# A change to a kernel

A Trainium2 kernel in Tile. Each change is traced through the code before it is run; then its result is given, and at the end why.

## The inputs

From the reference program:

~~~python
kernel_name = 'mk_gps_d2_gnn_r8_627e7e'
~~~

The reference program's inputs, by name, type and shape:

~~~text
x: float32 [1250, 512]
src: int32 [40000]
dst: int32 [40000]
edge_attr_64: float32 [40000, 64]
L0_gnn_W_l: float32 [512, 512]
L0_gnn_b_l: float32 [512]
L0_gnn_W_r: float32 [512, 512]
L0_gnn_gamma: float32 [512]
L0_gnn_beta: float32 [512]
L0_mix_W_qk: float32 [1024, 512]
L0_ffn_attn_norm_w: float32 [512]
L0_ffn_wq: float32 [512, 512]
L0_ffn_wk: float32 [512, 512]
L0_ffn_wv: float32 [512, 512]
L0_ffn_wo: float32 [512, 512]
L0_ffn_ffn_norm_w: float32 [512]
L0_ffn_router_w: float32 [512, 8]
L0_ffn_w1: float32 [8, 512, 2048]
L0_ffn_w2: float32 [8, 2048, 512]
L1_gnn_u: float32 [1, 16]
L1_gnn_W1: float32 [576, 1024]
L1_gnn_b1: float32 [1024]
L1_gnn_W2: float32 [1024, 512]
L1_gnn_b2: float32 [512]
L1_mix_w_qkv: float32 [512, 1536]
L1_mix_proj_mat: float32 [8, 64, 64]
L1_mix_w_proj: float32 [512, 512]
L1_mix_b_proj: float32 [512]
L1_ffn_router_w: float32 [512, 8]
L1_ffn_w1: float32 [8, 512, 256]
L1_ffn_b1: float32 [8, 256]
L1_ffn_w2: float32 [8, 256, 512]
L1_ffn_b2: float32 [8, 512]
~~~

## The kernel

This version passes the check below. Parts that the changes do not touch are left out, as marked.

~~~python
import contextlib
import numpy as np
import concourse.bass as bass
import concourse.tile as tile
from concourse import mybir
F32 = mybir.dt.float32
F32R = mybir.dt.float32r
F16 = mybir.dt.float16
BF16 = mybir.dt.bfloat16
I32 = mybir.dt.int32
U32 = mybir.dt.uint32
AF = mybir.ActivationFunctionType
OP = mybir.AluOpType
AX = mybir.AxisListType
PSUM = bass.MemoryType.PSUM
DRAM = bass.MemoryType.DRAM
IND = bass.IndirectOffsetOnAxis
P = 125
NT = 10
N = P * NT
D = 512
KB = D // 128
CH = ((0, 500), (500, 500), (1000, 250))
NE = 40000
EG = 80
EJ = 4
EW = 38
EH = 8
# ... lines 29 to 34 stand in the diff
    def __init__(self, tc, I, out, caps0, caps1, upto=99, dump=None):
        self.tc, self.nc, self.I, self.out = tc, tc.nc, I, out
        self.caps0, self.caps1 = caps0, caps1
        self.upto, self.dump = upto, dump or {}
        self.n = 0
    def pool(self, name, bufs=1, side=None, space=None):
        kw = {} if space is None else {"space": space}
        if side is not None:
            kw["side"] = side
        if space is not DRAM:
            kw["reuse_waits"] = "tile"
        return self.tc.tile_pool(name=name, bufs=bufs, **kw)
    def nm(self, s):
        self.n += 1
        return f"{s}_{self.n}"
    def split(self, hi, lo, src, hi_eng="act", lo_eng="dve"):
        nc = self.nc
        if hi_eng == "act":
            nc.scalar.activation(hi, src, AF.Copy)
        elif hi_eng == "dve":
            nc.vector.tensor_copy(hi, src)
        else:
            nc.gpsimd.tensor_copy(hi, src)
        e = nc.vector if lo_eng == "dve" else nc.gpsimd
        e.tensor_tensor(lo, src, hi.bitcast(F32), op=OP.subtract)
    def rsqrt(self, pool, v, scale, eps, w, tag=""):
        nc, p = self.nc, v.shape[0]
        t = lambda s, d=F32: pool.tile([128, w], d, tag="rs" + tag + s, name=self.nm("rs" + s))[:p]
        a, m, r, x, y = t("a"), t("m", I32), t("r", I32), t("x"), t("y")
        nc.vector.tensor_scalar(a, v, scale, eps, op0=OP.mult, op1=OP.add)
        nc.vector.tensor_scalar(m, a.bitcast(I32), 1, None, op0=OP.logical_shift_right)
        nc.vector.tensor_scalar(r, m, -1, 0x5F3759DF, op0=OP.mult, op1=OP.add)
        cur = r.bitcast(F32)
        for k in range(3):
            nxt = t(f"n{k}")
            nc.vector.tensor_tensor(x, cur, cur, op=OP.mult)
            nc.vector.scalar_tensor_tensor(y, x, -0.5, a, op0=OP.mult, op1=OP.mult)
            nc.vector.scalar_tensor_tensor(nxt, y, 1.5, cur, op0=OP.add, op1=OP.mult)
            cur = nxt
        return cur
    def load_w(self, raw_pool, pool, src, m, tag, dma=None, lo_eng="dve", hi_eng="act", kb=KB, raw_tag="wraw"):
        nc = self.nc
        hi = pool.tile([128, kb, m], F32R, tag=tag + "h", name=self.nm(tag + "h"))
        lo = pool.tile([128, kb, m], F32R, tag=tag + "l", name=self.nm(tag + "l"))
        for k in range(kb):
            raw = raw_pool.tile([128, m], F32, tag=raw_tag, name=self.nm(raw_tag))
            (dma or nc.sync).dma_start(raw, src[:, k, :])
            self.split(hi[:, k, :], lo[:, k, :], raw, lo_eng=lo_eng, hi_eng=hi_eng)
        return hi, lo
    def mm3(self, out, terms, start=True, stop=True):
        nc = self.nc
        seq = []
        for (ah, al), (bh, bl) in terms:
            seq += [(ah, bh), (ah, bl), (al, bh)]
        for i, (a, b) in enumerate(seq):
            nc.tensor.matmul(out, a, b, start=start and i == 0, stop=stop and i == len(seq) - 1)
# ... lines 91 to 93 left out
    def emit(self):
        nc, tc = self.nc, self.tc
        with contextlib.ExitStack() as es:
            self.const = es.enter_context(self.pool("const"))
            self.dram = es.enter_context(self.pool("dram", space=DRAM))
            c = self.const
            self.ident = c.tile([128, 128], F32, name="ident")
            nc.sync.dma_start(self.ident, self.I["ident"])
            C = self.C = {}
# ... lines 103 to 106 left out
            self.rdeg = self.dram.tile([1, N], F32, name="rdeg")
            self.B = self.dram.tile([EH * N, D + 4], F32, name="B")
            self.layer0()
    def layer0(self):
# ... lines 111 to 116 stand in the diff
                right = contextlib.ExitStack()
                pN = right.enter_context(self.pool("l0n", side="right"))
                self.xN = (pN.tile([P, NT, D], F32R, name="xNh"), pN.tile([P, NT, D], F32R, name="xNl"))
                pA = right.enter_context(self.pool("l0a", side="right"))
                self.A = pA.tile([P, N * NT], F16, name="A")
                self.front(pA)
                pM = e2.enter_context(self.pool("l0m"))
# ... lines 124 to 140 stand in the diff
            if "x2" in self.dump:
                nc.sync.dma_start(self.dump["x2"], self.acc)
            self.refill(self.B, max(self.caps1))
            self.edge_general()
            self.layer1()
    def edges(self, pA, one, wk, ps):
        nc, tc, I, ident = self.nc, self.tc, self.I, self.ident
# ... lines 148 to 150 left out
        tmp = ep.enter_context(self.pool("fre", side="right"))
        t = lambda s, w=P * EJ: tmp.tile([EG, w], F32, name="e" + s)
        sf, df, sh, sl, dr, ky, st = t("sf"), t("df"), t("sh"), t("sl"), t("dr"), t("ky"), t("st", 4)
# ... lines 154 to 159 left out
        nc.vector.tensor_reduce(st[:, 0:1], df, AX.X, OP.min)
        nc.vector.tensor_reduce(st[:, 1:2], df, AX.X, OP.max)
        nc.vector.tensor_scalar(st[:, 0:1], st[:, 0:1], float(N - EW), None, op0=OP.min)
        nc.vector.tensor_tensor(st[:, 2:3], st[:, 1:2], st[:, 0:1], op=OP.subtract)
        nc.vector.tensor_scalar(st[:, 3:4], st[:, 0:1], float(NT), None, op0=OP.mult)
        nc.vector.tensor_scalar(dr, df, st[:, 0:1], None, op0=OP.subtract)
        nc.vector.tensor_scalar(sh, sf, 1.0 / P, -62.0 / P, op0=OP.mult, op1=OP.add)
        nc.vector.tensor_scalar(sh, sh, MAGIC, None, op0=OP.add)
        nc.vector.tensor_scalar(sh, sh, MAGIC, None, op0=OP.subtract)
        nc.vector.scalar_tensor_tensor(sl, sh, -float(P), sf, op0=OP.mult, op1=OP.add)
        nc.vector.scalar_tensor_tensor(ky, dr, float(NT), sh, op0=OP.mult, op1=OP.add)
# ... lines 171 to 173 left out
        self.drd = self.dram.tile([P, EJ * EG], F32, name="drd")
# ... lines 175 to 177 left out
        for v, dst in ((ky, kyT), (sl, slT), (dr, drT)):
            pt = ps.tile([P, EJ, EG], F32, tag="mm", name=self.nm("pe"))
# ... lines 180 to 191 left out
        def group(g, psh):
# ... lines 193 to 200 left out
            with tc.issue_after(adds[-3].ins) if len(adds) > 2 else contextlib.nullcontext():
                at = nc.vector.value_load(base10[:, g:g + 1], min_val=0, max_val=(N - EW) * NT)
# ... lines 203 to 205 left out
    def front(self, pA):
        nc, tc, I = self.nc, self.tc, self.I
        A, ident, xT, xN = self.A, self.ident, self.xT, self.xN
        es = contextlib.ExitStack()
        one = es.enter_context(self.pool("fr1", bufs=1))
        wk = es.enter_context(self.pool("frw", bufs=2))
# ... lines 212 to 218 left out
        ph = contextlib.ExitStack()
        ph1 = [ph.enter_context(self.pool("frk", bufs=2)), ph.enter_context(self.pool("frk1"))]
        mv = one.tile([P, NT, 2], F32, name="mv")
        x = {}
        def norm(h):
            for i in range(5 * h, 5 * h + 5):
                x[i] = wk.tile([P, D], F32, tag="x", bufs=5, name=self.nm("x"))
                nc.sync.dma_start(x[i], I["x"][i * P:(i + 1) * P, :])
                s6 = wk.tile([P, 6], F32, tag="s6", name=self.nm("s6"))
                nc.vector.bn_stats(s6, x[i])
                nc.vector.bn_aggr(mv[:, i, :], s6)
            r = self.rsqrt(wk, mv[:, 5 * h:5 * h + 5, 1], 1.0, 1e-5, 5)
            for k in range(5):
                i = 5 * h + k
                xn = ph1[0].tile([P, D], F32, tag="xn", bufs=3, name=self.nm("xn"))
                nc.vector.tensor_scalar(xn, x[i], mv[:, i, 0:1], r[:, k:k + 1], op0=OP.subtract, op1=OP.mult)
                self.split(xN[0][:, i, :], xN[1][:, i, :], xn)
                pt = psm.tile([128, KB, P], F32, tag="mm", name=self.nm("tp"))
                for kb in range(KB):
                    nc.tensor.transpose(pt[:, kb, :], xn[:, kb * 128:(kb + 1) * 128], ident[:P, :P])
                s = slice(i * P, (i + 1) * P)
                self.split(xT[0][:, :, s], xT[1][:, :, s], pt)
# ... lines 241 to 247 left out
        W = {}
# ... lines 249 to 251 left out
        def mixk(i):
# ... lines 253 to 258 left out
            kh = ph1[0].tile([P, D], F32R, tag="kh", name=self.nm("kh"))
            kl = ph1[0].tile([P, D], F32R, tag="kl", name=self.nm("kl"))
# ... lines 261 to 268 left out
        def kvout():
            ps1 = psm.tile([128, KB, 2], F32, tag="mm", name="ksum")
# ... lines 271 to 313 left out
        def turn():
            ph.close()
            ph1[:] = [None, es.enter_context(self.pool("frq1"))]
            weights("q")
# ... lines 318 to 329 left out
    def neighbours(self, pA, mT):
        nc, tc, I = self.nc, self.tc, self.I
        A, xN = self.A, self.xN
        Av = A.rearrange("p (d s) -> p s d", s=NT)
        with contextlib.ExitStack() as es:
# ... lines 335 to 337 left out
            ps = es.enter_context(self.pool("psa", bufs=4, space=PSUM))
# ... lines 339 to 372 left out
    def general(self, mT, flag):
        nc, tc = self.nc, self.tc
        rv = nc.values_load(flag, min_val=0, max_val=1)
        BK, NB = 250, 8
        with contextlib.ExitStack() as es:
# ... lines 378 to 380 left out
            ps = es.enter_context(self.pool("psge", space=PSUM))
# ... lines 382 to 392 left out
            W = BK * NB // NT
            acc = one.tile([P, W, NT], F32, name="gacc")
            rd = one.tile([128, W], F32, name="grd")
            for o in list(range(0, N - W, W)) + [N - W]:
# ... lines 397 to 420 left out
                nc.scalar.dma_start(self.rdeg[:, o:o + W], rd[0:1, :])
                for m in range(KB):
                    w = slice(m * 128, (m + 1) * 128)
                    pt = ps.tile([128, W], F32, tag="m", name="gpm")
                    for k in range(2):
                        for s in range(NT):
                            nc.tensor.matmul(pt, self.xN[k].bitcast(F32)[:, s, w], acc[:, :, s],
                                             start=k == 0 and s == 0, stop=k == 1 and s == NT - 1)
                    a32 = wk.tile([128, W], F32, name="ga32")
                    nc.vector.tensor_tensor(a32, pt, rd, op=OP.mult)
                    self.split(mT[0][:, m, o:o + W], mT[1][:, m, o:o + W], a32)
    def gnn0(self, mT, hT):
        nc, tc, I, xT, ident = self.nc, self.tc, self.I, self.xT, self.ident
        with contextlib.ExitStack() as es:
            one = es.enter_context(self.pool("g01"))
            wk = es.enter_context(self.pool("g0w", bufs=2))
            ps = es.enter_context(self.pool("psg", bufs=4, space=PSUM))
            vec = one.tile([128, 3, KB], F32, name="gvec")
            nc.sync.dma_start(vec, I["gnn0v"])
            Wl = self.load_w(wk, one, I["wl"], D, "wl")
            Wr = self.load_w(wk, one, I["wr"], D, "wr")
            for m in range(KB):
                w = slice(m * 128, (m + 1) * 128)
                st = wk.tile([128, 3, 6], F32, tag="bst", name=self.nm("bst"))
                for c, (o, n) in enumerate(CH):
                    pt = ps.tile([128, 500], F32, tag="g", name=self.nm("g"))[:, :n]
                    self.mm3(pt, [((Y[0][:, kb, w], Y[1][:, kb, w]), (X[0][:, kb, o:o + n], X[1][:, kb, o:o + n]))
                                  for Y, X in ((Wr, xT), (Wl, mT)) for kb in range(KB)])
                    h = hT[:, m, o:o + n]
                    nc.scalar.activation(h, pt, AF.Relu, bias=vec[:, 0, m:m + 1])
                    nc.vector.bn_stats(st[:, c, :], h)
                mv = wk.tile([128, 2], F32, tag="bmv", name=self.nm("bmv"))
                nc.vector.bn_aggr(mv, st)
                r = self.rsqrt(wk, mv[:, 1:2], 1.0, 1e-5, 1)
                g = wk.tile([128, 2], F32, tag="bg", name=self.nm("bg"))
                nc.vector.tensor_tensor(g[:, 0:1], r, vec[:, 1, m:m + 1], op=OP.mult)
                nc.vector.tensor_tensor(g[:, 1:2], mv[:, 0:1], g[:, 0:1], op=OP.mult)
                nc.vector.tensor_tensor(g[:, 1:2], vec[:, 2, m:m + 1], g[:, 1:2], op=OP.subtract)
# ... lines 459 to 471 stand in the diff
            for o in range(0, NT, 2):
                ids = range(o, min(o + 2, NT))
# ... lines 474 to 480 stand in the diff
                        nc.tensor.transpose(pt[:, m * 128:(m + 1) * 128], hT[:, m, rows], ident)
                    nc.vector.tensor_tensor(r, pt, r, op=OP.add)
                    nc.sync.dma_start(acc[rows, :], r)
                    if "x1" in self.dump:
                        nc.sync.dma_start(self.dump["x1"][rows, :], r)
                    s6 = wk.tile([P, 6], F32, tag="s6", name=self.nm("s6"))
                    nc.vector.bn_stats(s6, r)
                    nc.vector.bn_aggr(mv[:, i, :], s6)
                    xs[i] = r
                rs = self.rsqrt(wk, mv[:, o:o + k, 1], 1.0, 1e-5, k)
                v = wk.tile([P, 2, 2], F32, tag="v", name=self.nm("v"))
                nc.vector.tensor_tensor(v[:, 0, :k], rs, rs, op=OP.mult)
                nc.vector.tensor_tensor(v[:, 0, :k], v[:, 0, :k], mv[:, o:o + k, 1], op=OP.mult)
# ... lines 494 to 502 stand in the diff
                        nc.tensor.transpose(pt[:, (i - o) * P:(i - o + 1) * P], ts[i][:, kb * 128:(kb + 1) * 128], ident[:P, :P])
                    h, l = (U[q][kb // 2][:, kb % 2, o * P:(o + k) * P] for q in range(2))
# ... lines 505 to 541 stand in the diff
                nc.vector.tensor_tensor(b[:, :, :X], pt[:, :4, X:], bc(cs[:, 1, i, :X], X), op=OP.mult)
                nc.vector.tensor_tensor(b[:, :, X:], pt[:, :4, :X], bc(cs[:, 1, i, X:], X), op=OP.mult)
                v = d["v"]
                for h in range(2):
# ... lines 546 to 562 stand in the diff
                mx = wk.tile([P, 10], F32, tag="mx", bufs=6, name=self.nm("mx"))
                for c, o in enumerate(range(0, n, CW)):
# ... lines 565 to 574 stand in the diff
                if k > 1:
                    nc.vector.tensor_reduce(mx[:, 3:4], mx[:, :k], AX.X, OP.max)
# ... lines 577 to 583 stand in the diff
                    nc.vector.tensor_reduce(mx[:, 8:9], mx[:, 5:5 + k], AX.X, OP.add)
                nc.vector.reciprocal(mx[:, 9:10], mx[:, 8:9] if k > 1 else mx[:, 5:6])
                return p, mx[:, 9:10]
# ... lines 587 to 598 stand in the diff
                            if full or not (a == 1 and b == 0):
                                u = (j + a) % 4 * P
                                nc.tensor.transpose(tp[:, a, b, :], ps[b][(j + a) // 4][:, u:u + P], ident[:P, :P])
                    if full:
                        self.split(ph, pl, tp)
                    else:
                        nc.gpsimd.memset(ph.bitcast(F32)[:, 1, 0, :], 0.0)
                        nc.gpsimd.memset(pl.bitcast(F32)[:, 1, 0, :], 0.0)
                        self.split(ph[:, 0], pl[:, 0], tp[:, 0])
                        self.split(ph[:, 1, 1], pl[:, 1, 1], tp[:, 1, 1])
                    for a in range(2):
                        for k, x in enumerate((ph, pl)):
                            nc.tensor.matmul(o, v[:, j + a, h, :], x[:, a].rearrange("p b c -> p (b c)"),
                                             start=j == 0 and a == 0 and k == 0, stop=j == last and a == 1 and k == 1)
                nc.scalar.activation(acc[main, :], o[other, :], AF.Copy)
                nc.vector.tensor_tensor(acc[main, :], o[main, :], acc[main, :], op=OP.add)
            def finish(hp, q, acc, rs):
# ... lines 616 to 645 stand in the diff
            nxt = first(0)
# ... lines 647 to 687 stand in the diff
        with self.pool("fill") as p:
            z = p.tile([116, D + 4], F32, name="z")
            nc.gpsimd.memset(z[:, :D], 0.0)
            nc.gpsimd.memset(z[:, D:], FAR)
            for e in range(EH):
                r = -(-most // 116)
                dst = self.B[e * N:e * N + 116 * r, :].rearrange("(p r) d -> p r d", r=r)
                nc.scalar.dma_start(dst, z.unsqueeze(1).to_broadcast([116, r, D + 4]))
    def refill(self, rows, most):
        nc = self.nc
        with self.pool("fill2") as p:
            z = p.tile([116, 4], F32, name="z2")
            nc.gpsimd.memset(z, FAR)
            for e in range(EH):
                r = -(-most // 116)
                dst = self.B[e * N:e * N + 116 * r, D:].rearrange("(p r) d -> p r d", r=r)
                nc.scalar.dma_start(dst, z.unsqueeze(1).to_broadcast([116, r, 4]))
    def moe(self, rt, caps, w1, w2, nf, fb, gelu, dst, bias=None, side=None):
        nc, tc, ident = self.nc, self.tc, self.ident
        CM = max(caps)
        _, ers = nc.values_load_multi_w_load_instructions(rt.erI, engines=[mybir.EngineType.SP], min_val=0, max_val=EH - 1)
        with contextlib.ExitStack() as es:
            wk = es.enter_context(self.pool("mow", bufs=2))
            psY = es.enter_context(self.pool("psY", space=PSUM))
            psH = es.enter_context(self.pool("psH", bufs=2, space=PSUM))
            psT = es.enter_context(self.pool("psX", bufs=2, space=PSUM))
            def piece(src, er, f, shape, name):
                raw = wk.tile([128, fb * D], F32, tag="raw", bufs=3, name=self.nm("raw"))
                nc.sync.dma_start(raw, src[bass.ds(er * nf + f, 1)].rearrange("o p x -> (o p) x"))
                p = [wk.tile([128, fb * D], F32R, tag="w" + h, bufs=3, name=self.nm(name + h)) for h in "hl"]
                self.split(p[0], p[1], raw)
                return [q.rearrange("p (a b) -> p a b", a=shape) for q in p]
            E = {}
            fillers = side(wk, psT) if side else []
            def take(r):
                er, cap = ers[r], caps[r]
                d = E[r] = dict(ts=[(o, min(128, cap - o)) for o in range(0, cap, 128)], gates=[], mine=[])
                X = d["X"] = [wk.tile([128, KB, CM], F32R, tag="x" + h, name=self.nm("x" + h)) for h in "hl"]
                for o, n in d["ts"]:
                    xr = wk.tile([128, D + 4], F32, tag="xr", bufs=4, name=self.nm("xr"))
                    nc.sync.dma_start(xr[:n], self.B[bass.ds(er * N + o, n), :])
                    tp = psT.tile([128, KB, 128], F32, tag="t", name=self.nm("xt"))
# ... lines 730 to 744 left out
            def hidden(r, f):
                d, cap, X = E[r], caps[r], E[r]["X"]
                A = piece(w1, ers[r], f, KB, "w1")
                d["w2"] = d.get("w2", {})
                d["w2"][f] = piece(w2, ers[r], f, fb, "w2")
                hT = [wk.tile([128, fb, CM], F32R, tag="h" + h, name=self.nm("h" + h)) for h in "hl"]
# ... lines 751 to 779 left out
            def give(r):
                d = E.pop(r)
                for (o, n), (gt, tk) in zip(d["ts"], d["gates"]):
                    tp = psT.tile([128, D], F32, tag="t", name=self.nm("yt"))
# ... lines 784 to 811 left out
    def overflow(self, rt, caps, w1, w2, nf, fb, gelu, dst, bias):
        nc, tc, C, ident = self.nc, self.tc, self.C, self.ident
        rv = nc.values_load(rt.flag, min_val=0, max_val=1)
        K = -(-(N - min(caps)) // P)
        with contextlib.ExitStack() as es:
# ... lines 817 to 819 left out
            ps = es.enter_context(self.pool("psov", bufs=2, space=PSUM))
# ... lines 821 to 827 left out
            want, at, on = (one.tile(W3, F32, name="ov" + s) for s in ("w", "a", "o"))
# ... lines 829 to 838 left out
            load = lambda t, w, engines, top: nc.values_load(flat(t)[:, bass.ds(w, 1)], engines=engines, min_val=0, max_val=top)
            with tc.For_i(0, EH * K, K) as ek:
# ... lines 841 to 846 left out
                with tc.For_i(0, K, 1) as k:
                    with tc.If(load(onI, ek + k, mybir.ALL_ENGINES, 1) > 0):
# ... lines 849 to 865 left out
                        uT = one.tile([128, KB, P], F32, name="ovu")
                        tp = ps.tile([128, KB, P], F32, tag="t", name="ovt")
# ... lines 868 to 872 left out
                        for f in range(nf):
# ... lines 874 to 877 left out
                            for q in range(fb):
                                ph = ps.tile([128, P], F32, tag="h", name="ovhp")
# ... lines 880 to 901 left out
    def edge_sums(self, wk, ps):
        nc, tc, I = self.nc, self.tc, self.I
# ... lines 904 to 912 left out
        def group(g):
            k = g % 2
            if k == 0:
                raw = wk.tile([P, 2 * EJ, 64], F32, tag="er", bufs=2, name=self.nm("er"))
# ... lines 917 to 924 left out
            with tc.issue_after(adds[-3].ins) if len(adds) > 2 else contextlib.nullcontext():
                at = nc.vector.value_load(self.baseI[:, g:g + 1], min_val=0, max_val=N - EW)
# ... lines 927 to 930 left out
        nc, tc, I, sT = self.nc, self.tc, self.I, self.sT
# ... lines 932 to 967 left out
    def layer1(self):
        nc, tc, I, ident, acc = self.nc, self.tc, self.I, self.ident, self.acc
        with contextlib.ExitStack() as es:
# ... lines 971 to 980 left out
            raw = lambda: wk.tile([128, D], F32, tag="raw", name=n_("raw"))
# ... lines 982 to 1013 left out
            S = [big.tile([128, N], F32R, name="S" + s) for s in "hl"]
            for o, n in CH:
                rd = wk.tile([128, 500], F32, tag="xs", bufs=4, name=n_("rd"))[:, :n]
# ... lines 1017 to 1031 left out
                    xs[i] = wk.tile([P, D], F32, tag="xs", bufs=4, name=n_("xs"))
# ... lines 1033 to 1104 left out
                    r = wk.tile([P, D], F32, tag="xs", bufs=4, name=n_("xs"))
# ... lines 1106 to 1110 left out
            rt = self.rt1 = Router(self, 1, I["rw1"])
            for c, (o, n) in enumerate(CH):
# ... lines 1113 to 1121 left out
                for b in range(o // P, (o + n) // P, 2):
# ... lines 1123 to 1144 left out
                        x3 = xs[i] = wk.tile([P, D], F32, tag="xs", bufs=4, name=n_("xs"))
# ... lines 1146 to 1153 left out
                    rs = self.rsqrt(wk, mv2[:, :, 1], 1.0, 1e-5, 2)
                    for i in (b, b + 1):
# ... lines 1156 to 1159 left out
                        uT = [so[:, k] for k in range(2)]
                        rt.tile(i, row, uT, wk, pst, psm, "m")
            rt.ranks(self.caps1, wk, psm, "m")
        self.moe(rt, self.caps1, I["moe1w1"], I["moe1w2"], 1, 2, AF.Gelu_apprx_tanh, self.out, bias=I["moe1b"])
class Router:
    def __init__(self, g, k, rw):
        nc, c, name = g.nc, g.const, f"r{k}"
        self.g, self.k = g, k
        t = lambda s, shape, d=F32: c.tile(shape, d, tag="rt" + s, name=name + s)
        self.w = [t("w" + s, [128, KB, EH], F32R) for s in "hl"]
        raw = t("raw", [128, KB, EH])
        nc.sync.dma_start(raw, rw)
        g.split(self.w[0], self.w[1], raw)
        self.acc = [t(f"acc{k}", [P, EH], BF16) for k in range(2)]
# ... lines 1174 to 1180 left out
    def tile(self, i, row, uT, wk, psT, ps1, pg="o"):
        g, nc, C = self.g, self.g.nc, self.g.C
        tp = psT.tile([128, KB, P], F32, tag="t", name=g.nm("rtp"))
        for kb in range(KB):
            nc.tensor.transpose(tp[:, kb, :], row[:, kb * 128:(kb + 1) * 128], g.ident[:P, :P])
        g.split(uT[0], uT[1], tp)
        pl = ps1.tile([P, EH], F32, tag=pg, name=g.nm("lg"))
        g.mm3(pl, [((uT[0][:, kb, :], uT[1][:, kb, :]), (self.w[0][:, kb, :], self.w[1][:, kb, :])) for kb in range(KB)])
        t = lambda s, shape, d=F32: wk.tile(shape, d, tag="r" + s, bufs=2, name=g.nm("r" + s))
        lg, m8, i8 = t("lg", [P, EH]), t("m8", [P, EH]), t("i8", [P, EH], U32)
        nc.vector.tensor_copy(lg, pl)
        nc.vector.max(m8, lg)
        nc.vector.max_index(i8, m8, lg)
        ix, gt, at, ri = t("ix", [P, 2]), t("gt", [P, 2]), t("at", [P, 2]), t("ri", [P, 2], I32)
        nc.vector.tensor_copy(ix, i8[:, :2])
        oh = t("oh", [P, 2, EH])
        nc.vector.tensor_tensor(oh, C["iota"][:P, :EH].unsqueeze(1).to_broadcast([P, 2, EH]),
                                ix.unsqueeze(2).to_broadcast([P, 2, EH]), op=OP.is_equal)
        sel = t("sel", [P, EH], BF16)
        nc.vector.tensor_tensor(sel, oh[:, 0, :], oh[:, 1, :], op=OP.add)
        pp = ps1.tile([P, EH], F32, tag=pg, name=g.nm("pp"))
        old, new = self.acc[i % 2], self.acc[(i + 1) % 2]
        nc.tensor.matmul(pp, C["tri"], sel, start=True, stop=False)
        nc.tensor.matmul(pp, C["one"][:, :P], old, start=False, stop=True)
        nc.vector.tensor_tensor(new, old, sel, op=OP.add)
        nc.vector.tensor_tensor(oh, oh, pp.unsqueeze(1).to_broadcast([P, 2, EH]), op=OP.mult)
        nc.vector.tensor_reduce(at, oh, AX.X, OP.add)
        nc.vector.scalar_tensor_tensor(ri, ix, float(N), at, op0=OP.mult, op1=OP.add)
        e2 = t("e2", [P, 2])
        nc.vector.tensor_tensor(e2[:, 0:1], m8[:, 1:2], m8[:, 0:1], op=OP.subtract)
        nc.scalar.activation(e2[:, 0:1], e2[:, 0:1], AF.Exp)
        nc.vector.tensor_scalar(e2[:, 1:2], e2[:, 0:1], 1.0, None, op0=OP.add)
        nc.vector.reciprocal(gt[:, 0:1], e2[:, 1:2])
        nc.vector.tensor_tensor(gt[:, 1:2], e2[:, 0:1], gt[:, 0:1], op=OP.mult)
        nc.gpsimd.tensor_copy(row[:, D:D + 1], C["tok"][:, i:i + 1])
        nc.gpsimd.tensor_copy(row[:, D + 1:D + 3], gt)
        nc.gpsimd.tensor_copy(row[:, D + 3:D + 4], ix[:, 0:1])
        for k in range(2):
            s = nc.gpsimd.indirect_dma_start(out=g.B[:, :], out_offset=IND(ap=ri[:, k:k + 1], axis=0), in_=row,
                                             in_offset=None)
            for q in self.scat:
                g.tc.declare_no_dep(s.ins, q.ins, reason="each row goes to a place of its own")
            self.scat.append(s)
    def ranks(self, caps, wk, ps1, pg="o"):
        g, nc, C = self.g, self.g.nc, self.g.C
        t = lambda s, shape: wk.tile(shape, F32, tag="k" + s, bufs=1, name=g.nm("k" + s))
        pc = ps1.tile([128, EH], F32, tag=pg, name=g.nm("pc"))
        nc.tensor.matmul(pc, C["one"], self.acc[NT % 2], start=True, stop=True)
        key, cm, cr = t("key", [128, EH]), t("cm", [128, EH, EH]), t("cr", [128, EH])
        iota = C["iota"][:, :EH]
        B3 = [128, EH, EH]
        b1 = lambda a: a.unsqueeze(1).to_broadcast(B3)
        b2 = lambda a: a.unsqueeze(2).to_broadcast(B3)
        nc.vector.tensor_copy(self.cnt, pc)
        nc.vector.scalar_tensor_tensor(key, self.cnt, float(EH), iota, op0=OP.mult, op1=OP.subtract)
        nc.vector.tensor_tensor(cm, b1(key), b2(key), op=OP.is_gt)
        nc.vector.tensor_reduce(self.rank, cm, AX.X, OP.add)
        r1 = t("r1", B3)
        nc.vector.tensor_tensor(r1, b1(self.rank), b2(iota), op=OP.is_equal)
        nc.vector.tensor_tensor(cm, r1, b1(iota), op=OP.mult)
        nc.vector.tensor_reduce(self.er, cm, AX.X, OP.add)
        nc.vector.tensor_copy(self.erI, self.er[0:1, :])
        nc.vector.tensor_tensor(cm, r1, b1(self.cnt), op=OP.mult)
        nc.vector.tensor_reduce(cr, cm, AX.X, OP.add)
        nc.vector.tensor_tensor(cr, cr, C["caps"][:, self.k, :], op=OP.is_gt)
        nc.vector.tensor_reduce(key[:, 0:1], cr, AX.X, OP.max)
        nc.vector.tensor_copy(self.flag, key[0:1, 0:1])
def emit(tc, I, out, caps0, caps1, **kw):
    Gps(tc, I, out, caps0, caps1, **kw).emit()
def layout(inputs):
    f = {k: np.asarray(v) for k, v in inputs.items()}
    rows = lambda w: np.ascontiguousarray(w.reshape(-1, 128, w.shape[-1]).transpose(1, 0, 2))
# ... lines 1253 to 1256 left out
    a["ident"] = np.eye(128, dtype=np.float32)
    a["iota16"] = np.tile(np.concatenate([np.arange(P), np.arange(EW * NT)]).astype(np.float16), (P, 1))
    a["wqk"] = rows(f["L0_mix_W_qk"].T)
    a["wl"] = rows(f["L0_gnn_W_l"].T)
    a["wr"] = rows(f["L0_gnn_W_r"].T)
    cols = lambda v: v.reshape(-1, 128).T
    a["gnn0v"] = np.ascontiguousarray(np.stack([cols(f["L0_gnn_" + k]) for k in ("b_l", "gamma", "beta")], 1))
    a["normw"] = cols(f["L0_ffn_attn_norm_w"])
    half = lambda w: w.reshape(D, 8, 32, 2).transpose(0, 1, 3, 2).reshape(D, 4, 128)
    qkv = np.concatenate([half(f["L0_ffn_wq"]), half(f["L0_ffn_wk"]), f["L0_ffn_wv"].reshape(D, 4, 128)], 2)
    a["wqkv"] = qkv.reshape(KB, 128, 4, 384).transpose(1, 2, 0, 3)
    a["wo"] = rows(f["L0_ffn_wo"])
    a["rope"] = rope()
    a["ffnw"] = f["L0_ffn_ffn_norm_w"].reshape(1, D)
    a["rw0"] = rows(f["L0_ffn_router_w"])
    a.update(constants())
    a["ea"] = f["edge_attr_64"].reshape(EG // 4, 4 * EJ, P, 64).transpose(0, 2, 1, 3).reshape(EG // 4, P, -1)
    qkv = f["L1_mix_w_qkv"]
    a["l1q"], a["l1k"], a["l1v"] = rows(qkv[:, :D].T), rows(qkv[:, D:2 * D].T), rows(qkv[:, 2 * D:])
    a["proj"] = f["L1_mix_proj_mat"].reshape(KB, 2, 64, 64).transpose(1, 2, 0, 3)
    a["wp"], a["b2"], a["bp"] = rows(f["L1_mix_w_proj"]), f["L1_gnn_b2"].reshape(1, D), f["L1_mix_b_proj"].reshape(1, D)
    w1 = f["L1_gnn_W1"]
    a["w1"], a["w1e"] = rows(w1[:D]), np.concatenate([w1[D:], w1[D:]])[:, None, :]
    a["w2"], a["b1"] = rows(f["L1_gnn_W2"]), cols(f["L1_gnn_b1"])
    a["rw1"] = rows(f["L1_ffn_router_w"])
    a["moe1w1"] = f["L1_ffn_w1"].reshape(EH, KB, 128, 256).transpose(0, 2, 1, 3).reshape(EH, 128, 1024)
    a["moe1w2"] = f["L1_ffn_w2"].reshape(EH, 2, 128, D).transpose(0, 2, 1, 3).reshape(EH, 128, 1024)
    bc = lambda b: b.reshape(EH, -1, 128).transpose(0, 2, 1)
# ... lines 1285 to 1297 stand in the diff
    import jax.numpy as jnp
    inv = 1.0 / 10000.0 ** (jnp.arange(0, 64, 2, dtype=jnp.float32) / 64)
    ang = np.asarray(jnp.arange(N, dtype=jnp.float32)[:, None] * inv[None, :])
    c, s = (np.asarray(f(ang)).astype(np.float32) for f in (jnp.cos, jnp.sin))
    t = np.stack([np.concatenate([c, c], 1), np.concatenate([-s, s], 1)])
    return t.reshape(2, NT, P, 64).transpose(2, 0, 1, 3)
def kernel(**inputs):
# ... lines 1305 to 1308 left out
    I = {k: nc.dram_tensor("in_" + k, a.shape, mybir.dt.from_np(a.dtype), kind="ExternalInput").ap() for k, a in arrays.items()}
    out = nc.dram_tensor("out", (N, D), F32, kind="ExternalOutput").ap()
# ... lines 1311 to 1314 left out
~~~

## The check

Each version is built for the chip and then run in the instruction-level simulator with its race detector on. The run must end, and the outputs must be finite and agree with the reference within bounds. A version can fail by a data race, a semaphore race, a deadlock, NaN or inf, wrong values, a read of memory that it has not written, or a refusal by the build. The simulator fills memory that was never written with NaN and refuses most reads of bytes that still belong to an earlier tile. Tile gives a tile its slot at its first write; tiles of one tag take their slots in the order in which the code first writes them, while other ready work may be reordered; a deadlock over slots is found when the kernel is built.

## Change 1, to the kernel above

~~~diff
--- before.py
+++ after.py
@@ -29,6 +29,8 @@
 MAGIC = 12582912.0
 FAR = 1048576.0
 CAP = 512
+BS, BT, BM = 4, 2, 1
+BP, BH, BR = 7, 3, 1
 CAPS0 = (464, 400, 384, 336, 304, 288, 288, 272)
 CAPS1 = (480, 400, 384, 352, 320, 304, 288, 272)
 class Gps:
@@ -111,6 +113,7 @@
         nc, tc, I = self.nc, self.tc, self.I
         with contextlib.ExitStack() as es:
             acc = self.acc = self.dram.tile([N, D], F32, name="acc")
+            self.t0 = self.dram.tile([N, D], F32, name="t0d")
             with contextlib.ExitStack() as e2:
                 pT = e2.enter_context(self.pool("l0t"))
                 xT = self.xT = (pT.tile([128, KB, N], F32R, name="xTh"), pT.tile([128, KB, N], F32R, name="xTl"))
@@ -124,17 +127,17 @@
                 mT = (pM.tile([128, KB, N], F32R, name="mTh"), pM.tile([128, KB, N], F32R, name="mTl"))
                 self.neighbours(pA, mT)
                 right.close()
+                self.at1 = es.enter_context(self.pool("at1", side="right"))
+                self.prepare()
                 hp = contextlib.ExitStack()
                 pH = hp.enter_context(self.pool("l0h", side="right"))
                 hT = pH.tile([128, KB, N], F32, name="hT")
                 self.gnn0(mT, hT)
             slots = es.enter_context(self.pool("slots", bufs=12))
-            hp2 = es.enter_context(self.pool("l0hh"))
-            H = self.H = hp2.tile([P, NT, D], F32, name="H")
-            U = self.pre0(hT, H, slots)
+            U = self.pre0(hT, slots)
             hp.close()
             self.fill(self.B, max(self.caps0 + self.caps1))
-            self.attention(U, H, slots)
+            self.attention(U, slots)
         with contextlib.ExitStack() as es:
             self.edge = es.enter_context(self.pool("edge"))
             self.moe(self.rt0, self.caps0, I["moe0w1"], I["moe0w2"], 4, 4, AF.Gelu, self.acc[:, :], side=self.edge_sums)
@@ -459,13 +462,13 @@
                 for o, n in CH:
                     h = hT[:, m, o:o + n]
                     nc.scalar.activation(h, h, AF.Identity, scale=g[:, 0:1], bias=g[:, 1:2])
-    def pre0(self, hT, H, slots):
+    def pre0(self, hT, slots):
         nc, tc, I, ident, acc = self.nc, self.tc, self.I, self.ident, self.acc
         U = [[slots.tile([128, 2, N], F32R, tag="s", name=f"u{k}{h}") for h in range(2)] for k in range(2)]
         with contextlib.ExitStack() as es:
             one = es.enter_context(self.pool("p01", side="right"))
             wk = es.enter_context(self.pool("p0w", bufs=2, side="right"))
-            ps = es.enter_context(self.pool("psp", bufs=3, space=PSUM))
+            ps = es.enter_context(self.pool("psp", bufs=2, space=PSUM))
             w = one.tile([128, KB], F32, name="nw")
             nc.sync.dma_start(w, I["normw"])
             mv = one.tile([P, NT, 2], F32, name="mv0")
@@ -474,7 +477,7 @@
                 k, xs, ts = len(ids), {}, {}
                 for i in ids:
                     rows = slice(i * P, (i + 1) * P)
-                    r = wk.tile([P, D], F32, tag="x1", bufs=4, name=self.nm("x1"))
+                    r = wk.tile([P, D], F32, tag="x1", bufs=3, name=self.nm("x1"))
                     nc.sync.dma_start(r, acc[rows, :])
                     pt = ps.tile([P, D], F32, tag="t", name=self.nm("gt"))
                     for m in range(KB):
@@ -494,9 +497,11 @@
                 r2 = self.rsqrt(wk, v[:, 0, :k], 1.0, 1e-5, k, "b")
                 for i in ids:
                     q = i - o
-                    nc.vector.tensor_scalar(H[:, i, :], xs[i], mv[:, i, 0:1], rs[:, q:q + 1], op0=OP.subtract, op1=OP.mult)
-                    ts[i] = wk.tile([P, D], F32, tag="t0", bufs=4, name=self.nm("t0"))
-                    nc.scalar.activation(ts[i], H[:, i, :], AF.Copy, scale=r2[:, q:q + 1])
+                    h = wk.tile([P, D], F32, tag="h0", bufs=3, name=self.nm("h0"))
+                    nc.vector.tensor_scalar(h, xs[i], mv[:, i, 0:1], rs[:, q:q + 1], op0=OP.subtract, op1=OP.mult)
+                    nc.scalar.dma_start(self.t0[i * P:(i + 1) * P, :], h)
+                    ts[i] = wk.tile([P, D], F32, tag="t0", bufs=3, name=self.nm("t0"))
+                    nc.scalar.activation(ts[i], h, AF.Copy, scale=r2[:, q:q + 1])
                 for kb in range(KB):
                     pt = ps.tile([128, 2 * P], F32, tag="u", name=self.nm("ut"))[:, :k * P]
                     for i in ids:
@@ -505,37 +510,41 @@
                     nc.scalar.activation(h, pt, AF.Copy, scale=w[:, kb:kb + 1])
                     nc.vector.scalar_tensor_tensor(l, pt, w[:, kb:kb + 1], h.bitcast(F32), op0=OP.mult, op1=OP.subtract)
         return U
-    def attention(self, U, H, slots):
+    def prepare(self):
+        nc, I, one = self.nc, self.I, self.at1
+        self.cs = one.tile([P, 2, NT, 64], F32, name="cs")
+        nc.sync.dma_start(self.cs, I["rope"])
+        self.mask, self.id16 = (one.tile([P, P], BF16, name=n) for n in ("mask", "id16"))
+        nc.sync.dma_start(self.mask, I["causal"])
+        nc.sync.dma_start(self.id16, I["ident16"])
+        self.pair = {}
+        self.load_pair(0)
+    def load_pair(self, hp):
+        self.pair[hp] = dict(W=self.load_w(self.at1, self.at1, self.I["wqkv"][:, hp], 384, "wa", raw_tag="waraw"))
+    def attention(self, U, slots):
         nc, tc, I, ident = self.nc, self.tc, self.I, self.ident
         HP, DH = 4, 64
         CW = 4 * P
+        cs, pair = self.cs, self.pair
         with contextlib.ExitStack() as es:
-            one = es.enter_context(self.pool("at1", side="right"))
+            one = self.at1
+            left = es.enter_context(self.pool("atl"))
+            aT = left.tile([128, HP, N], F32, name="aT")
             wk = es.enter_context(self.pool("atw", bufs=2, side="right"))
-            psS = es.enter_context(self.pool("psS", bufs=4, space=PSUM))
-            psT = es.enter_context(self.pool("psT", bufs=2, space=PSUM))
-            ps1 = es.enter_context(self.pool("ps1", bufs=1, space=PSUM))
-            cs = one.tile([P, 2, NT, DH], F32, name="cs")
-            nc.sync.dma_start(cs, I["rope"])
-            mask = one.tile([P, P], F32, name="mask")
-            nc.sync.dma_start(mask, I["causal"])
-            pair = {}
-            def load(hp):
-                W = self.load_w(wk, one, I["wqkv"][:, hp], 6 * DH, "wa", raw_tag="waraw")
-                pair[hp] = dict(W=W, **{n: slots.tile([128, 2, N] if n != "v" else [P, NT, 2, 128], F32R, tag="s",
-                                                      name=f"{n}{hp}") for n in ("q", "kh", "kl", "v")})
-            def load_o(hp):
-                raw = wk.tile([128, D], F32, tag="P", bufs=6, name=self.nm("wor"))
-                nc.sync.dma_start(raw, I["wo"][:, hp, :])
-                w = pair[hp]["wo"] = [one.tile([128, D], F32R, tag="wo" + s, name=self.nm("wo" + s)) for s in "hl"]
-                self.split(w[0], w[1], raw)
+            psS = es.enter_context(self.pool("psS", bufs=BS, space=PSUM))
+            psT = es.enter_context(self.pool("psT", bufs=BT, space=PSUM))
+            psM = es.enter_context(self.pool("psM", bufs=BM, space=PSUM))
+            psO = es.enter_context(self.pool("psO", bufs=8 - BS - BT - BM, space=PSUM))
+            def open_pair(hp):
+                pair[hp].update({n: slots.tile([128, 2, N] if n != "v" else [P, NT, 2, 128], F32R, tag="s", name=f"{n}{hp}")
+                                 for n in ("q", "kh", "kl", "v")})
             def project(hp, i):
                 d, t = pair[hp], slice(i * P, (i + 1) * P)
-                pt = ps1.tile([P, 6, DH], F32, tag="m", name=self.nm("pj"))
+                pt = psM.tile([P, 6, DH], F32, tag="m", name=self.nm("pj"))
                 self.mm3(pt, [((U[0][kb // 2][:, kb % 2, t], U[1][kb // 2][:, kb % 2, t]),
                                (d["W"][0][:, kb, :], d["W"][1][:, kb, :])) for kb in range(KB)])
-                a = wk.tile([P, 4, DH], F32, tag="ra", name=self.nm("ra"))
-                b = wk.tile([P, 4, DH], F32, tag="rb", name=self.nm("rb"))
+                a = one.tile([P, 4, DH], F32, tag="ra", bufs=2, name=self.nm("ra"))
+                b = one.tile([P, 4, DH], F32, tag="rb", bufs=2, name=self.nm("rb"))
                 X = DH // 2
                 bc = lambda ap, w: ap.unsqueeze(1).to_broadcast([P, 4, w])
                 nc.vector.tensor_tensor(a, pt[:, :4, :], bc(cs[:, 0, i, :], DH), op=OP.mult)
@@ -546,17 +555,19 @@
                     hi, lo = slice(h * DH, h * DH + DH), slice((1 - h) * DH, (1 - h) * DH + DH)
                     self.split(v[:, i, h, hi], v[:, i, h, lo], pt[:, 4 + h, :])
                 nc.gpsimd.tensor_tensor(a, a, b, op=OP.add)
-                g = wk.tile([P, 3, 2, 2, DH], F32R, tag="rg", bufs=1, name=self.nm("rg"))
+                g = one.tile([P, 3, 2, 2, DH], F32R, tag="rg", bufs=BR, name=self.nm("rg"))
                 nc.scalar.activation(g[:, 0, :, 0, :], a[:, 0:2, :], AF.Copy)
                 nc.gpsimd.tensor_tensor(g[:, 0, :, 1, :], a[:, 0:2, :], g.bitcast(F32)[:, 0, :, 0, :], op=OP.subtract)
                 kk = a[:, 2:4, :].unsqueeze(2).to_broadcast([P, 2, 2, DH])
                 nc.scalar.activation(g[:, 1], kk, AF.Copy)
                 nc.gpsimd.tensor_tensor(g[:, 2], kk, g.bitcast(F32)[:, 1], op=OP.subtract)
-                for n, name in enumerate(("q", "kh", "kl")):
-                    tp = psT.tile([128, 2, P], F32, tag="t", name=self.nm("qt"))
-                    for h in range(2):
-                        nc.tensor.transpose(tp[:, h, :], g.bitcast(F32)[:, n, h, :, :].rearrange("p a b -> p (a b)"), ident[:P, :P])
-                    nc.scalar.activation(d[name][:, :, t], tp, AF.Copy)
+                def turn():
+                    for n, name in enumerate(("q", "kh", "kl")):
+                        tp = psT.tile([128, 2, P], F32, tag="t", name=self.nm("qt"))
+                        for h in range(2):
+                            nc.tensor.transpose(tp[:, h, :], g.bitcast(F32)[:, n, h, :, :].rearrange("p a b -> p (a b)"), ident[:P, :P])
+                        self.turned = nc.scalar.activation(d[name][:, :, t], tp, AF.Copy)
+                return turn
             def scores(hp, h, i):
                 d, n = pair[hp], (i + 1) * P
                 blocks = []
@@ -565,10 +576,11 @@
                     e = min(o + CW, n)
                     w = e - o + (e - o) % 2
                     S = psS.tile([P, CW], F32, tag="S", name=self.nm("S"))
-                    for k, name in enumerate(("kh", "kl")):
-                        nc.tensor.matmul(S[:, :w], d["q"][:, h, i * P:(i + 1) * P], d[name][:, h, o:o + w], start=k == 0, stop=k == 1)
+                    q = d["q"][:, h, i * P:(i + 1) * P]
+                    nc.tensor.matmul(S[:, :w], q, d["kh"][:, h, o:o + w], start=True, stop=False)
                     if e == n:
-                        nc.vector.tensor_tensor(S[:, e - o - P:e - o], S[:, e - o - P:e - o], mask, op=OP.add)
+                        nc.tensor.matmul(S[:, e - o - P:e - o], self.id16, self.mask, start=False, stop=False)
+                    nc.tensor.matmul(S[:, :w], q, d["kl"][:, h, o:o + w], start=False, stop=True)
                     nc.vector.tensor_reduce(mx[:, c:c + 1], S[:, :e - o], AX.X, OP.max)
                     blocks.append((S, e - o))
                 k = len(blocks)
@@ -577,7 +589,7 @@
                 nc.vector.tensor_scalar(mx[:, 4:5], mx[:, 3:4] if k > 1 else mx[:, 0:1], -0.125, None, op0=OP.mult)
                 p = []
                 for c, (S, w) in enumerate(blocks):
-                    t = wk.tile([P, CW], F32, tag="P", bufs=6, name=self.nm("P"))
+                    t = wk.tile([P, CW], F32, tag="P", bufs=BP, name=self.nm("P"))
                     nc.scalar.activation(t[:, :w], S[:, :w], AF.Exp, bias=mx[:, 4:5], scale=0.125, accum_out=mx[:, 5 + c:6 + c])
                     p.append(t)
                 if k > 1:
@@ -587,12 +599,12 @@
             def values(hp, h, q, ps, acc):
                 v, main = pair[hp]["v"], slice(h * DH, h * DH + DH)
                 other = slice((1 - h) * DH, (1 - h) * DH + DH)
-                o = ps1.tile([128, 2 * P], F32, tag="o", name=self.nm("o"))
+                o = psO.tile([128, 2 * P], F32, tag="o", name=self.nm("o"))
                 last = 2 * q
                 for j in range(0, 2 * q + 2, 2):
                     tp = psT.tile([P, 2, 2, P], F32, tag="t", name=self.nm("pt"))
-                    ph = wk.tile([P, 2, 2, P], F32R, tag="ph", bufs=3, name=self.nm("ph"))
-                    pl = wk.tile([P, 2, 2, P], F32R, tag="pl", bufs=3, name=self.nm("pl"))
+                    ph = wk.tile([P, 2, 2, P], F32R, tag="ph", bufs=BH, name=self.nm("ph"))
+                    pl = wk.tile([P, 2, 2, P], F32R, tag="pl", bufs=BH, name=self.nm("pl"))
                     full = j < last
                     for a in range(2):
                         for b in range(2):
@@ -616,30 +628,31 @@
                 tp = psT.tile([128, 2 * P], F32, tag="t", name=self.nm("rt"))
                 for b in range(2):
                     nc.tensor.transpose(tp[:, b * P:(b + 1) * P], rs[b].rearrange("p a b -> p (a b)"), ident[:P, :P])
-                nc.vector.tensor_tensor(acc, acc, tp, op=OP.mult)
-                at = [wk.tile([128, 2 * P], F32R, tag="at" + s, name=self.nm("at" + s)) for s in "hl"]
-                self.split(at[0], at[1], acc, lo_eng="pool")
-                w = pair[hp]["wo"]
-                for b in range(2):
-                    i, t = 2 * q + b, slice(b * P, (b + 1) * P)
-                    pt = ps1.tile([P, D], F32, tag="m", name=self.nm("wo"))
-                    self.mm3(pt, [((at[0][:, t], at[1][:, t]), w)])
-                    nc.vector.tensor_tensor(H[:, i, :], pt, H[:, i, :], op=OP.add)
-            load(0)
+                nc.vector.tensor_tensor(aT[:, hp, 2 * q * P:(2 * q + 2) * P], acc, tp, op=OP.mult)
             items = [(hp, q, h) for hp in range(HP) for q in range(5) for h in range(2)]
+            open_pair(0)
             todo = [(0, i) for i in range(NT)]
+            turns, later = [], []
             st = {}
+            def some(n):
+                for _ in range(n):
+                    if todo:
+                        turns.append(project(*todo.pop(0)))
+            def turn_all():
+                while turns:
+                    turns.pop(0)()
             def first(n):
                 hp, q, h = items[n]
                 while todo and todo[0] <= (hp, 2 * q + 1):
-                    project(*todo.pop(0))
+                    some(1)
+                turn_all()
                 if h == 0:
                     st["rs"] = [wk.tile([P, 2, DH], F32, tag="rs", bufs=4, name=self.nm("rs")) for b in range(2)]
                     st["acc"] = wk.tile([128, 2 * P], F32, tag="oa", name=self.nm("oa"))
                 ps = []
                 for b in range(2):
                     p, r = scores(hp, h, 2 * q + b)
-                    nc.vector.tensor_copy(st["rs"][b][:, h, :], r.to_broadcast([P, DH]))
+                    nc.gpsimd.tensor_copy(st["rs"][b][:, h, :], r.to_broadcast([P, DH]))
                     ps.append(p)
                 return ps, st["acc"], st["rs"]
             post = None
@@ -647,41 +660,70 @@
             for n, (hp, q, h) in enumerate(items):
                 if q == 0 and h == 0:
                     if hp + 1 < HP:
-                        load(hp + 1)
+                        self.load_pair(hp + 1)
+                        open_pair(hp + 1)
                         todo += [(hp + 1, i) for i in range(NT)]
-                    load_o(hp)
-                    if hp + 1 == HP:
-                        post = self.ffn0_in(H, slots, wk, ps1, psT)
+                    else:
+                        post = self.ffn0_in(aT, slots, wk, psM, psT, later)
+                some(1)
                 cur = nxt
                 if n + 1 < len(items):
                     nxt = first(n + 1)
-                if todo:
-                    project(*todo.pop(0))
                 values(hp, h, q, cur[0], cur[1])
+                for k, u in [z for z in later if z[0] <= n]:
+                    u()
+                later[:] = [z for z in later if z[0] > n]
                 if h == 1:
                     finish(hp, q, cur[1], cur[2])
                     if post:
-                        post(2 * q)
-            self.rt0.ranks(self.caps0, wk, ps1)
-    def ffn0_in(self, H, slots, wk, ps1, psT):
+                        post(n, 2 * q)
+            for k, u in later:
+                u()
+            self.rt0.ranks(self.caps0, wk, psM, "m")
+    def ffn0_in(self, aT, slots, wk, psM, psT, later):
         nc, I, acc = self.nc, self.I, self.acc
         fw = slots.tile([P, D], F32, tag="s", name="fw")
-        nc.sync.dma_start(fw, I["ffnw"].to_broadcast([P, D]))
+        wraw = slots.tile([128, KB, D], F32, tag="s", name="woraw")
+        with self.tc.issue_after(self.turned.ins):
+            nc.scalar.dma_start(wraw, I["wo"])
+            nc.scalar.dma_start(fw, I["ffnw"].to_broadcast([P, D]))
+        wo = [slots.tile([128, KB, D], F32R, tag="s", name="wo" + s) for s in "hl"]
+        for k in range(KB):
+            self.split(wo[0][:, k], wo[1][:, k], wraw[:, k])
         rt = self.rt0 = Router(self, 0, I["rw0"])
-        def pair(o):
-            rows = slots.tile([P, 2, D + 4], F32, tag="s", name=self.nm("rows"))
+        def pair(n, o):
+            at = slots.tile([128, 2, KB, 2 * P], F32R, tag="s", name=self.nm("at"))
+            a = aT[:, :, o * P:(o + 2) * P]
+            hi = nc.scalar.activation(at[:, 0], a, AF.Copy)
+            nc.gpsimd.tensor_tensor(at[:, 1], a, at.bitcast(F32)[:, 0], op=OP.subtract)
+            HR = slots.tile([P, 2, 2 * D + 4], F32, tag="s", name=self.nm("H"))
+            H, rows = HR[:, :, D + 4:], HR[:, :, :D + 4]
+            t = slice(o * P, (o + 2) * P)
+            with self.tc.issue_after(hi.ins):
+                nc.scalar.dma_start(H, self.t0[t, :].rearrange("(k p) d -> p k d", p=P))
             sq = wk.tile([P, 2], F32, tag="sq", name=self.nm("sq"))
-            for k in range(2):
-                h, t = H[:, o + k, :], slice((o + k) * P, (o + k + 1) * P)
+            def out(k):
+                pt = psM.tile([P, D], F32, tag="m", name=self.nm("wo"))
+                s = slice(k * P, (k + 1) * P)
+                self.mm3(pt, [((at[:, 0, hp, s], at[:, 1, hp, s]), (wo[0][:, hp], wo[1][:, hp])) for hp in range(KB)])
+                h, t = H[:, k, :], slice((o + k) * P, (o + k + 1) * P)
+                nc.vector.tensor_tensor(h, pt, h, op=OP.add)
                 if "attn0" in self.dump:
                     nc.sync.dma_start(self.dump["attn0"][t, :], h)
                 nc.gpsimd.dma_start(acc[t, :], h, accum_op=OP.add)
                 nc.scalar.activation(rows[:, k, :D], h, AF.Square, accum_out=sq[:, k:k + 1])
-            rs = self.rsqrt(wk, sq, 1.0 / D, 1e-5, 2)
-            for k in range(2):
-                nc.vector.scalar_tensor_tensor(rows[:, k, :D], H[:, o + k, :], rs[:, k:k + 1], fw, op0=OP.mult, op1=OP.mult)
-                uT = slots.tile([128, 2, KB, P], F32R, tag="s", name=self.nm("uT"))
-                rt.tile(o + k, rows[:, k, :], (uT[:, 0], uT[:, 1]), wk, psT, ps1)
+            def norm():
+                out(0)
+                out(1)
+                rs = self.rsqrt(wk, sq, 1.0 / D, 1e-5, 2)
+                for k in range(2):
+                    nc.vector.scalar_tensor_tensor(rows[:, k, :D], H[:, k, :], rs[:, k:k + 1], fw, op0=OP.mult, op1=OP.mult)
+            def choose(k):
+                uT = at.rearrange("p a b c -> p (a b c)")[:, k * 1000:(k + 1) * 1000].rearrange("p (a b c) -> p a b c", a=2, b=KB)
+                rt.tile(o + k, rows[:, k, :], (uT[:, 0], uT[:, 1]), wk, psT, psM, "m")
+            later.append((n + 1, norm))
+            later.append((n + 2, lambda: choose(0)))
+            later.append((n + 3, lambda: choose(1)))
         return pair
     def fill(self, rows, most):
         nc = self.nc
@@ -1285,13 +1327,13 @@
     a["moe1b"] = np.concatenate([bc(f["L1_ffn_b1"]), bc(f["L1_ffn_b2"])], 2)
     a["moe0w1"] = f["L0_ffn_w1"].reshape(EH, KB, 128, 4, 512).transpose(0, 3, 2, 1, 4).reshape(EH * 4, 128, 2048)
     a["moe0w2"] = f["L0_ffn_w2"].reshape(EH, 4, 4, 128, D).transpose(0, 1, 3, 2, 4).reshape(EH * 4, 128, 2048)
-    a["causal"] = np.triu(np.full((P, P), -1e9, np.float32), 1)
     return {k: np.ascontiguousarray(v) for k, v in a.items()}
 def constants():
     import ml_dtypes
     b = ml_dtypes.bfloat16
     full = lambda v, p: np.tile(np.asarray(v, np.float32).reshape(1, -1), (p, 1))
     return {"c_iota": full(np.arange(EH), 128), "c_tri": np.triu(np.ones((P, P), np.float32), 1).astype(b),
+            "causal": np.triu(np.full((P, P), -2.0 ** 30, np.float32), 1).astype(b), "ident16": np.eye(P, dtype=np.float32).astype(b),
             "c_one": np.ones((P, 128), b), "c_caps": full([CAPS0, CAPS1], 128).reshape(128, 2, EH),
             "iota32": full(np.arange(EW), P), "iota250": full(np.arange(250), P), "c_tok": np.arange(N, dtype=np.float32).reshape(NT, P).T}
 def rope():
~~~

### Trace

1. Hunks in order.
 - Constants BS, BT, BM = 4, 2, 1; BP, BH, BR = 7, 3, 1.
 - `layer0`: DRAM tile `t0d`; pool `at1` opened early on the right; `H` removed; `slots` stays at `bufs=12`.
 - `pre0`: `psp` from 3 to 2 buffers, `x1` and `t0` at 3, new tag `h0`, h stored to `self.t0`.
 - `prepare`/`load_pair`: cs, bf16 mask and identity, weights of pair 0.
 - `attention`: new `aT`; PSUM pools psS, psT, psM, psO; `project` returns a deferred `turn`.
 - `scores`: the mask is added by a bf16 matmul.
 - `finish`: the product goes to `aT`; the loop drives `later`.
 - `ffn0_in`: `fw`, `wraw`, two `wo`, and per pair `at` and `HR`, all tag "s" of `slots`.
 - Layout: `causal` becomes bf16 with -2^30; `ident16` is added.

2. PSUM in `attention`: 4 + 2 + 1 + (8-4-2-1) = 8 banks; the widest tile, `[P, 500]` F32, is 2000 bytes, and `[P, D]` is 2048. In `pre0`, tags "t" and "u" at two buffers take 4 banks. These fit.

3. Mask matmul. Is it legal, and does it add the right thing? `self.id16` and `self.mask` are [125,125] bf16 in SBUF, written by the DMAs of `prepare`. The product is identity times mask, so -2^30 lands above the diagonal, exact in bf16. The `kh` matmul with `start=True` has set the bits over `S[:, :w]`, so the mask matmul adds, as the Trainium skill's PSUM page gives for a matmul without `first_mm`. All three run on TensorE in order. For i=0, w is 126: column 125 of `kh` comes from project(0,1), which `first(0)` issues because (0,1) <= (0,1). The reduce reads only `:e - o`. This closes.

4. `t0` DRAM. Rows are written in `pre0` for i = 0..9 and read as `self.t0[t, :]` in `pair`. Both go through a Tile DRAM tile, so the dependency is tracked. Every row is written before the first read.

5. `rg` with BR = 1 and deferred turns. In `first(0)`, project(0,0) and project(0,1) are both written before `turn_all()`. The second `g` must wait for the transposes of turn(0), which stand later in the code. Does turn(0) need anything of project(0,1)? It needs its own `g`, psT, and slots for `q0`, `kh0`, `kl0`, none held by project(0,1). Work on other tags may be reordered, so turn(0) can go first. No cycle appears here.

6. `load_pair(1)` at n=0 reuses the single `wah`/`wal` buffers while pair 0 still projects. The new weights wait for project(0,9); those projections need pair 0's weights, `U`, `cs`, psM, their own tiles and, through the single `rg`, the turns before them, and none of these needs pair 1's weights. No cycle here either.

7. Projection schedule. `first(0)` takes indices 0 and 1 (index = 10*hp + i). Each trip then does `some(1)`, so trip n projects index n+2: n=0 gives (0,2), n=8 gives (1,0), n=28 gives (3,0), n=30 gives (3,2), n=37 gives (3,9). The `while` in `first(n+1)` needs at most index n+2, so it never takes more. Every projection reads all four `U` tiles through `U[0][kb // 2]` and `U[1][kb // 2]`, so `U` is released only after project(3,9), at n=37.

8. Slots up to n=29. `U` holds 4. Pair 0 takes 4. Pair 1, first written at n=8, takes the last 4. Pair 2 starts at n=18, after pair 0's final use at n=9. Pair 3 starts at n=28, after pair 1's at n=19. At n=29 the holders are U, pair 2 and pair 3: 12. It fits exactly, with pair 2 released after `values` of n=29.

9. Slots at n=30. U 4 + pair 3's 4 = 8. `ffn0_in` first-writes `wraw`, `fw`, `wo` hi and `wo` lo: 12. After the four splits `wraw` is released, leaving 11 held. `fw` is read by every `norm`, and both `wo` by every `out`, so these three stay.

10. Slots at n=31. `finish` is followed by `post(31, 0)`. `at` is written by `hi = nc.scalar.activation(at[:, 0], a, AF.Copy)` and takes the twelfth slot. `HR` is then written first by `nc.scalar.dma_start(H, ...)` and needs a thirteenth. Can any holder be released early?
 - Pair 3's q, kh, kl and v serve items up to n=39.
 - `fw` and `wo` serve later pairs.
 - `at` is read by `out` at n=32 and as `uT` in `choose` at n=33 and 34.
 - Only `U` can go, and it waits for project(3,9).
 The count agrees with the earlier code, which held U 4 + pair 3's 4 + `fw` + `rows` + two `uT` = 12.

11. Is that only a delay? `HR` could simply wait until n=37's projection, since other ready work may go ahead. The single psM bank decides it. At n=32 the order is `some(1)` for (3,4), then `later` runs `norm`, whose `out(0)` does `pt = psM.tile([P, D], F32, tag="m", ...)` and `self.mm3(pt, ...)`. That tile's reader is `nc.vector.tensor_tensor(h, pt, h, op=OP.add)`, where `h` lies in `HR`. At n=33, project(3,5) also takes `psM` tag "m". With BM = 1 and first writes of a tag in code order, project(3,5) cannot have the bank until `out(0)`'s tile is released.

12. The cycle: `HR` waits for a slot of `U`; `U` waits for project(3,9); project(3,5) to (3,9) wait for the "m" bank of `out(0)`; `out(0)`'s add waits for the DMA into `HR`. Could `out(0)`'s matmuls be put after the projections? The rule of first writes within one tag forbids it. The closing requests are fixed by program text, so no schedule avoids it.

13. Remaining places, briefly.
 - `uT` over `at`: 2 * 4 * 250 = 2000 elements are cut at 0:1000 and 1000:2000, each 2 * 4 * 125. `choose` writes after both `out` calls have read; tracked.
 - `HR` columns: rows 0:516, H 516:1028, disjoint.
 - GpSimd operands (`rs` copies, the `at` subtract) are in SBUF.
 - Space: `slots` takes 12 * 10240 = 122880 bytes, `aT` 20000, `at1` about 26.6 KB and `atw` roughly 32 KB. The constants are partly left out, so no total is formed; nothing printed shows an excess.

14. Weighing. Steps 3 to 6 and 13 leave no fault; steps 10 to 12 give one, certain on every schedule. The forecast is that the build's scheduler finds no instruction able to proceed near n=32 to 33 of the last head pair, and reports a deadlock over the slots of tag "s" and the single psM bank.

Verdict before the run: it deadlocks (chance of passing: 4 in 100).

### Result

The version deadlocked.

~~~text
DeadlockException: Deadlock detected!
Tile r1acc0_22816 (needed by I-22818, InstMemset from kernel.py::1216) is waiting for a slot of tag 'rtacc0' of pool 'const' (bufs=1); all of that tag's slots are held by r0acc0_11097.
Tile r1wh_22810 (needed by I-22814, InstActivation from kernel.py::55) is waiting for a slot of tag 'rtwh' of pool 'const' (bufs=1); all of that tag's slots are held by r0wh_11091.
Tile H_1887_11277 (needed by I-11589, InstTensorCopy from kernel.py::1257) is waiting for a slot of tag 's' of pool 'slots' (bufs=12); all of that tag's slots are held by at_1886_11274, fw_11077, kh3_9849, kl3_9850, q3_9848, u00_6688, u01_6689, u10_6690, u11_6691, v3_9851, woh_11081, wol_11082.
Tile wo_1910_11390 (needed by I-11391, InstMatmult from kernel.py::92) is waiting for a slot of tag 'm' of pool 'psM' (bufs=1); all of that tag's slots are held by wo_1909_11374.
If the tiles on a line above must be live at the same time, raise bufs= for their tag or give some of them another tag.
  line 1353, in kernel: with tile.TileContext(nc, schedule_with_timeline_sim=True) as tc:
~~~

## Trying a fix

Steps 10 to 12 found it: `H_1887` needs a thirteenth slot of tag 's', `u00` to `u11` among the 12 holders wait for project(3,9), and `wo_1910` waits for the `psM` bank that `wo_1909` keeps. A repair must release `U` before the first `HR`.

~~~diff
--- before.py
+++ after.py
@@ -666,5 +666,5 @@
                     else:
                         post = self.ffn0_in(aT, slots, wk, psM, psT, later)
-                some(1)
+                some(2 if hp == HP - 2 else 1)
                 cur = nxt
                 if n + 1 < len(items):
~~~

Trips 20 to 28 now take indices 22 to 39 in twos, so `U` is free before n=30. Pair 3 starts at n=24 with U, pair 2 and pair 3 holding 12; pair 1 ended at n=19. From n=31 on, pair 3, `fw`, both `wo` and two sets of `at` and `HR` make 11. No tile grows. Two projections before `turn_all` already occur in `first(0)`. The risk left is an unseen fault behind the deadlock, in space or values. Chance of passing: 80 in 100.

The patched version passed the check.

The pass confirms that the program can be ordered and that the checked values hold; it was not run on a chip. "A repair must release `U` before the first `HR`" is too strong: a further buffer or another tag for `HR` would also break the cycle, if space allows. The count of 11 is reached at n=33; at n=31 and n=32 there is one set of `at` and `HR`, which makes 9. The patch cures the fault, with no added wait or buffer. It gives up spreading pair 3's projections over the last head pair's trips.

## Why change 1 failed

The deciding rules are Tile's: a tile keeps its slot until its last user, and tiles of one tag are first written in code order. Together they make a late release of `U` a cycle and not a delay.

In the old kernel the peak while `U` was still held was 4 + 4 + `fw`, `rows` and two `uT` = 12, one below the 13 that the change asks for. H and the `wo` weights had other pools, so the tiles of tag "s" fitted without any of them waiting for `U`.

On a chip. The build stops while the instructions are being ordered, so no program exists and nothing reaches a chip.

The trace in hindsight. The verdict was right. Steps 7 and 9 to 12 decided it, and what they rest on holds: `U` held until n=37, twelve holders at n=31, and the one "m" bank between `HR` and the remaining projections. Step 10's remark that the count agrees with the earlier code is true only without `HR`; with it the change needs 13 slots.

Step 2 calls `[P, 500]` the widest tile. `[P, D]`, which it names next, is wider: its 2048 bytes fill a bank exactly, so the count of 8 banks stands.

Step 12 leaves out that `out(1)` is next in line for the bank; project(3,5) stands behind it. Step 10 names the DMA, first in code order, while the message reports I-11589, a TensorCopy, as the instruction that needs the tile.

The patched version settles the doubts of steps 3, 4, 5, 6 and 13 for the simulator, since it keeps those lines. Step 13's space remark rests on totals partly left out.

To carry over. When a change puts longer-lived tiles into a shared tag, list the holders at the trip where the new tile is first written. Then check whether some holder can be freed without work that itself waits for the new tile, directly or through the slots of another tag. If none can, the wait is a deadlock and not a delay.
